# A change to a kernel

A Trainium2 kernel in raw Bass. Each change is traced through the code before it is run; then its result is given, and at the end why.

## The inputs

From the reference program:

~~~python
kernel_name = 'mk_flamingo_gated_d4_seqx_r4_c07a69'
~~~

The reference program's inputs, by name, type and shape:

~~~text
x: float32 [32, 112, 256]
ctx_1024: float32 [32, 375, 256]
mask_BxS2_bk0: bool [32, 375]
mask_BxSxS2_fk0: float32 [32, 112, 375]
mask_BxS2_bf1: bool [32, 375]
mask_BxSxS2_ik1: int32 [32, 112, 375]
g_xattn: float32 [4]
g_ffn: float32 [4]
L0_xattn_Wq: float32 [256, 256]
L0_xattn_bq: float32 [256]
L0_xattn_Wk: float32 [256, 256]
L0_xattn_bk: float32 [256]
L0_xattn_Wo: float32 [256, 256]
L0_xattn_bo: float32 [256]
L0_ffn_Wr: float32 [256, 8]
L0_ffn_norm_w: float32 [8, 256]
L0_ffn_Wg: float32 [8, 256, 512]
L0_ffn_Wu: float32 [8, 256, 512]
L0_ffn_Wd: float32 [8, 512, 256]
L0_ffn_f_norm: float32 [256]
L0_ffn_fWg: float32 [256, 128]
L0_ffn_fWu: float32 [256, 128]
L0_ffn_fWd: float32 [128, 256]
L1_ffn_ew: float32 [6, 3]
L1_ffn_act_w: float32 [6]
L1_ffn_We: float32 [20, 256, 256]
L1_ffn_be: float32 [20, 256]
L1_ffn_Wq: float32 [6, 256, 256]
L1_ffn_Wk: float32 [6, 256, 256]
L1_ffn_Wv: float32 [6, 256, 256]
L1_ffn_Wo: float32 [6, 256, 256]
L1_ffn_ln_g: float32 [256]
L1_ffn_ln_b: float32 [256]
L2_xattn_Wq: float32 [256, 256]
L2_xattn_bq: float32 [256]
L2_xattn_Wk: float32 [256, 256]
L2_xattn_bk: float32 [256]
L2_xattn_Wv: float32 [256, 256]
L2_xattn_bv: float32 [256]
L2_xattn_Wo: float32 [256, 256]
L2_xattn_bo: float32 [256]
L2_ffn_ternary_weight: int32 [256, 256]
L2_ffn_bias: float32 [256]
L2_ffn_act_scale: float32 []
L3_xattn_gamma: float32 [256]
L3_xattn_beta: float32 [256]
L3_ffn_router_w: float32 [8, 256]
L3_ffn_router_b: float32 [8]
L3_ffn_expert_weights: float32 [8, 256, 256]
~~~

## The kernel

This version passes the check below. Parts that the changes do not touch are left out, as marked.

~~~python
import concourse.bass as bass
from concourse import mybir
from itertools import count as counter
F32 = mybir.dt.float32
U32 = mybir.dt.uint32
I32 = mybir.dt.int32
U8 = mybir.dt.uint8
ALU = mybir.AluOpType
ACT = mybir.ActivationFunctionType
AX = mybir.AxisListType
B, S, D, L = 32, 112, 256, 375
P = 128
# ... lines 13 to 23 left out
def sem(nc, name):
    return nc.alloc_semaphore(f"{name}_{next(SERIAL)}")
# ... lines 26 to 153 left out
def first_attention(k, m, t):
    nc = k.nc
    CT, XR, AHEAD, LAG = 4, 4, 10, 3
    with nc.cleanup_on_exit():
# ... lines 158 to 173 left out
        q_t = sb(nc, "q_t", [P, 2, DC, S], F32)
        qbk = sb(nc, "qbk", [S, B], F32)
        mask_f = sb(nc, "mask_f", [S, 2, L], F32)
        add = sb(nc, "add", [S, 2, L], F32)
        probs = sb(nc, "probs", [S, LAG, L], F32)
        neg_top = sb(nc, "neg_top", [S, LAG], F32)
        row_sum = sb(nc, "row_sum", [S, B], F32)
        gain = sb(nc, "gain", [S, B], F32)
        probs_t = sb(nc, "probs_t", [KR, 2, KC, S], F32)
        att_t = sb(nc, "att_t", [P, 2, DC, S], F32)
        XNT, Q, SCORE, PT, ATT, OUT = 0, 1, 2, 4, 5, 6
        TOKENS, ROUTED = 10, 3 * G
        XT = 256
        LOGITS, PLACES = (k.ps[0:S, ATT, 256 + i * G * E:256 + (i + 1) * G * E] for i in range(2))
        GROUP = 4
        fill = k.queue.rearrange("(n p r) d -> n p (r d)", n=k.zero_dmas, p=P)
        names = ("stats_done mean_done eps_added rstd_done normed bias_added xn_transposed xn_t_copied q_done q_copied qbk_done mask_copied masks_done "
                 "scores_done logits_done probs_done probs_transposed probs_t_copied att_done att_copied out_done inv_done gain_done residual_done")
        s = {n: sem(nc, n) for n in names.split()}
        ctx_loaded = [sem(nc, f"ctx{j}_loaded") for j in range(NB)]
        o = Fields()
        opening_storage(k, o)
        w.wqk = o.wk[0:S, 0, :]
        weighted = o.wq[0:S, :, :]
        q = Fields()
        shared_storage(k, q, w.pad, s)
        with nc.Block() as block:
            @block.sync
            def _(sp):
                opening_loads(k, w, o, sp)
                sp.wait_ge(o.s["zeros_ready"], 1)
                for j in range(CT, B):
                    sp.wait_ge(s["scores_done"], j - CT + 1)
                    sp.dma_start(w.ctx_t[:, j % CT, :, :], k.ctx_t_dram[j]).then_inc(w.ctx_t_loaded[j % CT], 16)
                    if j == 2 * CT:
                        for t, src in ((m.f_norm[:, :], (k.inputs["L0_ffn_f_norm"])), (m.fwg[:, :, :], k.inputs["L0_ffn_fWg"]),
                                       (m.fwu[:, :, :], k.inputs["L0_ffn_fWu"]), (m.fwd[:, :], k.inputs["L0_ffn_fWd"]),
                                       (m.wr[:, :, :], k.inputs["L0_ffn_Wr"])):
                            sp.dma_start(t, src).then_inc(m.s["shared_loaded"], 16)
                    if 2 * CT < j <= 2 * CT + E:
                        sp.dma_start(m.norm[:, j - 2 * CT - 1, :], (k.inputs["L0_ffn_norm_w"][j - 2 * CT - 1])).then_inc(m.s["norms_loaded"], 16)
                    if j == CT:
                        sp.dma_start(k.x_sb[:, BODY:B, :], k.inputs["x"][:, BODY:B, :]).then_inc(k.x_rest_loaded, 16)
                    if j == 2 * NB + E:
                        load_expert(k, m, sp, 0)
                    for n in range(2 * (j - CT - 1), min(2 * (j - CT), k.zero_dmas)):
                        if j > CT:
                            sp.dma_start(fill[n], k.zeros[:, :]).then_inc(k.queue_zeroed, 16)
                for j in range(NB):
                    sp.wait_ge(ctx_loaded[j], 16 * (B // NB))
            @block.gpsimd
            def _(pool):
                def norm_scale(g):
                    cut = slice(g * GROUP, (g + 1) * GROUP)
                    pool.wait_ge(s["mean_done"], (g + 1) * GROUP)
                    pool.tensor_scalar(var_eps[:, cut], mean_var[:, cut, 1], LN_EPS, None, ALU.add).then_inc(s["eps_added"], 1)
                    pool.wait_ge(s["eps_added"], g + 1)
                    pool.tensor_tensor(rstd[:, cut], var_eps[:, cut], k.neg_half[0:S, 0:GROUP], ALU.pow).then_inc(s["rstd_done"], 1)
                def copy_mask(j):
                    if j == 0:
                        pool.wait_ge(k.pad_loaded, 16)
                    if j == 4:
                        pool.wait_ge(k.pad_rest_loaded, 16)
                    pool.tensor_copy(mask_f[:, j % 2, :], w.pad[0:S, j * L:(j + 1) * L]).then_inc(s["mask_copied"], 1)
                def masks(j):
                    u = j % 2
                    pool.wait_ge(s["mask_copied"], j + 1)
                    pool.wait_ge(s["qbk_done"], j + 1)
                    if j >= 2:
                        pool.wait_ge(s["logits_done"], j - 1)
                    pool.tensor_scalar(add[:, u, :], mask_f[:, u, :], BIG, qbk[:, j:j + 1], ALU.mult, ALU.add).then_inc(s["masks_done"], 1)
                def add_bias(j):
                    x = batch(k.x_sb, j)
                    if j == 0:
                        pool.wait_ge(o.s["gbo_done"], 1)
                    pool.wait_ge(s["normed"], j + 1)
                    pool.tensor_tensor(x, x, w.gbo[:, :], ALU.add).then_inc(s["bias_added"], 1)
                def scatter(j):
                    g, turn = divmod(j - 20, G)
                    if j == 20:
# ... lines 254 to 260 stand in the diff
                norm_scale(1)
                for j in range(B):
                    if j + 1 < B:
                        copy_mask(j + 1)
                    if j % GROUP == 2 and j // GROUP + 2 < B // GROUP:
                        norm_scale(j // GROUP + 2)
                    if j == 4:
                        pool.iota(m.iota_i[:, :], pattern=[[1, E]], base=0, channel_multiplier=0).then_inc(m.s["iota_ready"], 1)
                        pool.iota(m.base_i[:, :], pattern=[[CAPACITY, E]], base=0, channel_multiplier=0).then_inc(m.s["iota_ready"], 1)
                    add_bias(j)
                    if j + 1 < B:
                        masks(j + 1)
                    n, turn = divmod(j - 8, HB)
                    if 0 <= n and turn == 0:
                        token_half_scales(k, m, pool, n)
                    if 0 <= j - 13 and (j - 13) % G == 0:
                        token_sizes(k, m, pool, (j - 13) // G)
                    if 0 <= j - 14 and (j - 14) % G == 0:
                        token_inverses(k, m, pool, (j - 14) // G)
                    scatter(j)
                scatter(B)
                scatter(B + 1)
                pool.wait_ge(t.scattered[1], 16 * 12)
                token_half_scales(k, m, pool, GH * LAST)
                scatter(B + 2)
                scatter(B + 3)
                pool.wait_ge(t.scattered[1], 16 * 16)
                shared_scatters(k, m, t, pool)
            @block.vector
            def _(dve):
                def statistics(j):
                    if GROUP <= j < 2 * NB and j % 2 == 0:
                        dve.wait_ge(k.x_loaded[j // 2], 16)
                    if j == 2 * NB:
                        dve.wait_ge(k.x_rest_loaded, 16)
                    dve.bn_stats(stats[:, j, :], batch(k.x_sb, j)).then_inc(s["stats_done"], 1)
                    dve.wait_ge(s["stats_done"], j + 1)
                    dve.bn_aggr(mean_var[:, j, :], stats[:, j, :]).then_inc(s["mean_done"], 1)
                def norm(j):
                    dve.wait_ge(s["rstd_done"], j // GROUP + 1)
                    dve.wait_ge(s["mean_done"], j + 1)
                    if j >= XR:
                        dve.wait_ge(s["xn_transposed"], j - XR + 1)
                    dve.tensor_scalar(xn[:, j % XR, :], batch(k.x_sb, j), mean_var[:, j, 0:1], rstd[:, j:j + 1], ALU.subtract, ALU.mult).then_inc(s["normed"], 1)
                def query_bias(j):
                    if j >= 2:
                        dve.wait_ge(s["qbk_done"], j - 1)
                    dve.tensor_tensor_reduce(out=weighted[:, j % 2, :], in0=xn[:, j % XR, :], in1=w.wqk, scale=1.0, scalar=w.bqbk[:, :],
                                             op0=ALU.mult, op1=ALU.add, accum_out=qbk[:, j:j + 1]).then_inc(s["qbk_done"], 1)
                def mask_scores(j):
                    u, v = j % 2, j % LAG
                    dve.wait_ge(s["scores_done"], j + 1)
                    dve.wait_ge(s["masks_done"], j + 1)
                    if j >= LAG:
                        dve.wait_ge(s["probs_transposed"], j - LAG + 1)
                    dve.tensor_tensor_reduce(out=probs[:, v, :], in0=k.ps[0:S, SCORE + u, 0:L], in1=add[:, u, :], scale=1.0, scalar=BIG,
                                             op0=ALU.add, op1=ALU.min, accum_out=neg_top[:, v:v + 1]).then_inc(s["logits_done"], 1)
                def row_gain(j):
                    cut = slice(j, j + 1)
                    dve.wait_ge(s["probs_done"], j + 1)
                    dve.reciprocal(gain[:, cut], row_sum[:, cut]).then_inc(s["inv_done"], 1)
                    dve.wait_ge(s["inv_done"], j + 1)
                    dve.tensor_scalar(gain[:, cut], gain[:, cut], k.tg[0:S, 0:1], None, ALU.mult).then_inc(s["gain_done"], 1)
                def residual(j):
                    x = batch(k.x_sb, j)
                    dve.wait_ge(s["gain_done"], j + 1)
                    dve.wait_ge(s["bias_added"], j + 1)
                    dve.wait_ge(s["out_done"], j + 1)
                    dve.scalar_tensor_tensor(x, k.ps[0:S, OUT + j % 2, 0:D], gain[:, j:j + 1], x, ALU.mult, ALU.add).then_inc(s["residual_done"], 1)
                def out_statistics(j):
                    dve.wait_ge(s["residual_done"], j + 1)
                    dve.bn_stats(m.stats[:, j, :], batch(k.x_sb, j)).then_inc(m.s["stats_done"], 1)
                def out_mean(j):
                    dve.wait_ge(m.s["stats_done"], j + 1)
                    dve.bn_aggr(m.mean_var[:, j, :], m.stats[:, j, :]).then_inc(m.s["mean_done"], 1)
                opening_vectors(k, w, o, s, dve, query_bias)
                for j in range(B + LAG + 1):
                    if j == 0:
                        for i in range(GROUP, 2 * GROUP):
                            statistics(i)
# ... lines 341 to 455 left out
            def _(pe):
# ... lines 457 to 500 left out
                def token_logits(b):
                    g, i = divmod(b, G)
                    n, at = divmod(b, HB)
# ... lines 504 to 509 left out
                    for c in range(DC):
                        mm = pe.matmul(LOGITS[:, i * E:(i + 1) * E], t.xr_t[n][:, c, at * S:(at + 1) * S], m.wr[:, c, :], start=c == 0, stop=c == DC - 1)
# ... lines 512 to 948 left out
PS = PAIR * S
# ... lines 950 to 969 left out
    net.be = sb(nc, "be", [P, EDGES, DC], F32)
# ... lines 971 to 983 left out
E, F, F4, TOP_K, CAPACITY = 8, 512, 128, 2, 1024
FC = F // P
G = NB
GH = 2
HB = G // GH
HS = HB * S
ROWS = E * CAPACITY
# ... lines 991 to 995 left out
def mixture_weights(k, w):
# ... lines 997 to 1007 left out
    w.counts = sb(nc, "counts", [S, E], F32)
    w.stats = sb(nc, "stats", [S, B, 6], F32)
    w.mean_var = sb(nc, "mean_var", [S, B, 2], F32)
    w.var_eps = sb(nc, "var_eps", [S, B], F32)
    w.rstd = sb(nc, "rstd", [S, B], F32)
    w.r_inv = sb(nc, "r_inv", [S, B], F32)
    w.xr_scale = sb(nc, "xr_scale", [S, B], F32)
    w.fetch_at = sb(nc, "fetch_at", [S, TOP_K, B], U32)
    w.coef = sb(nc, "coef", [S, TOP_K, B], F32)
    w.wg, w.wu, w.wd = [], [], []
    expert_slot(k, w)
    w.expert_loaded = [sem(nc, f"expert{e}_loaded") for e in range(E)]
    names = ("shared_loaded norms_loaded iota_ready gate_scaled up_scaled stats_done mean_done vars_scaled xr_scales_done sizes_done vars_shifted "
             "token_rstd_done r_invs_done")
    w.s = {n: sem(nc, n) for n in names.split()}
def expert_slot(k, w):
    w.wg.append(sb(k.nc, "wg", [P, DC, F], F32))
    w.wu.append(sb(k.nc, "wu", [P, DC, F], F32))
    w.wd.append(sb(k.nc, "wd", [P, FC, D], F32))
def token_half_scales(k, w, pool, n):
    cut = slice(n * HB, (n + 1) * HB)
    pool.wait_ge(w.s["mean_done"], (n + 1) * HB)
    pool.tensor_scalar(w.var_eps[:, cut], w.mean_var[:, cut, 1], 1.0 + RMS_EPS, LN_EPS * RMS_EPS, ALU.mult, ALU.add).then_inc(w.s["vars_scaled"], 1)
    pool.wait_ge(w.s["vars_scaled"], n + 1)
    pool.tensor_tensor(w.xr_scale[:, cut], w.var_eps[:, cut], k.neg_half[0:S, 0:HB], ALU.pow).then_inc(w.s["xr_scales_done"], 1)
def token_sizes(k, w, pool, g):
    cut = slice(g * G, (g + 1) * G)
    pool.wait_ge(w.s["vars_scaled"], GH * (g + 1))
    pool.tensor_tensor(w.r_inv[:, cut], w.var_eps[:, cut], k.half[0:S, 0:G], ALU.pow).then_inc(w.s["sizes_done"], 1)
    pool.wait_ge(w.s["xr_scales_done"], GH * (g + 1))
    pool.wait_ge(w.s["sizes_done"], g + 1)
    pool.tensor_scalar(w.var_eps[:, cut], w.mean_var[:, cut, 1], LN_EPS, None, ALU.add).then_inc(w.s["vars_shifted"], 1)
def token_inverses(k, w, pool, g):
    cut = slice(g * G, (g + 1) * G)
    pool.wait_ge(w.s["vars_shifted"], g + 1)
    pool.tensor_tensor(w.rstd[:, cut], w.var_eps[:, cut], k.neg_half[0:S, 0:G], ALU.pow).then_inc(w.s["token_rstd_done"], 1)
    pool.wait_ge(w.s["token_rstd_done"], g + 1)
    pool.tensor_tensor(w.r_inv[:, cut], w.r_inv[:, cut], w.rstd[:, cut], ALU.mult).then_inc(w.s["r_invs_done"], 1)
def routing_storage(k, w, net):
    nc = k.nc
    t = Fields()
    homes = (net.wq, net.wqh, net.wkh, net.wv)
    t.xr = [home[0:S].rearrange("p n c d -> p (n c) d")[:, 0:G, :] for home in homes]
    spare = net.wo[:, :, :, :].rearrange("p n c d -> p (n c d)")
    rests = [home[:, :, :, :].rearrange("p n c d -> p (n c d)")[:, G * D:G * D + DC * HS] for home in homes]
    rests += [spare[:, h * DC * HS:(h + 1) * DC * HS] for h in range(GH)]
    t.xr_t = [rest.rearrange("p (c s) -> p c s", c=DC) for rest in rests]
    taken = [GH * DC * HS]
    def piece(*dims):
        size = 1
        for d in dims:
            size *= d
        at = spare[0:S, taken[0]:taken[0] + size]
        taken[0] += size
        if len(dims) == 1:
            return at
        names = "abcd"[:len(dims)]
        return at.rearrange(f"p ({' '.join(names)}) -> p {' '.join(names)}", **dict(zip(names[1:], dims[1:])))
    t.logits = piece(G, E)
    t.top = piece(G)
    t.exps = piece(G, E)
    t.total = piece(G)
    t.probs = piece(G, E)
    t.best = piece(G, 8)
    t.best_at = piece(G, 8).bitcast(U32)
    t.best_f = piece(G, 8)
    t.route = piece(TOP_K, G, E)
    t.routes = piece(G, E)
    t.group_count = piece(E)
    t.place = piece(G, E)
    t.late = piece(G, E)
    t.picked = piece(2, TOP_K, G, E)
    t.row_late = piece(2, TOP_K, G)
    t.put_f = piece(TOP_K, G)
    t.put_at = piece(B // G, TOP_K, G).bitcast(U32)
    t.over = piece(G)
    t.kept = piece(G)
    t.shared_coef = piece(B // G, G)
    t.coef_sum = piece(G)
    t.self_gain = piece(G)
# ... lines 1088 to 1094 stand in the diff
    t.steps += 1
    ins.then_inc(t.s["dve_step"], 1)
    dve.wait_ge(t.s["dve_step"], t.steps)
def each(col, width):
    return col.unsqueeze(2).broadcast_to([S, G, width])
def token_norm(k, w, t, dve, x):
    g, j = divmod(x, G)
    dve.wait_ge(w.s["xr_scales_done"], x // HB + 1)
    dve.tensor_scalar(t.xr[g][:, j, :], k.x_sb[:, x, :], w.mean_var[:, x, 0:1], w.xr_scale[:, x:x + 1], ALU.subtract, ALU.mult).then_inc(t.s["normed"], 1)
def token_shift(k, w, t, dve, g, at):
    cut = slice(g * G, (g + 1) * G)
    dve.wait_ge(t.s["logits_done"], G * (g + 1))
    dve.wait_ge(w.s["r_invs_done"], g + 1)
    dve.tensor_tensor(t.logits, at.rearrange("p (g e) -> p g e", g=G), each(w.r_inv[:, cut], E), ALU.mult).then_inc(t.s["logits_taken"], 1)
    dve.wait_ge(t.s["logits_taken"], g + 1)
    linked(t, dve, dve.tensor_reduce(t.top, t.logits, AX.X, ALU.max))
    dve.tensor_tensor(t.logits, t.logits, each(t.top, E), ALU.subtract).then_inc(t.s["logits_read"], 1)
def token_exp(k, t, act, g):
    act.wait_ge(t.s["logits_read"], g + 1)
    act.activation(t.exps, t.logits, ACT.Exp).then_inc(t.s["exps_done"], 1)
def token_pick(k, w, t, dve, g):
    dve.wait_ge(t.s["exps_done"], g + 1)
    linked(t, dve, dve.tensor_reduce(t.total, t.exps, AX.X, ALU.add))
    linked(t, dve, dve.reciprocal(t.total, t.total))
    linked(t, dve, dve.tensor_tensor(t.probs, t.exps, each(t.total, E), ALU.mult))
    for j in range(G):
        ins = dve.max(t.best[:, j, :], t.probs[:, j, :])
    linked(t, dve, ins)
    for j in range(G):
        ins = dve.max_index(t.best_at[:, j, :], t.best[:, j, :], t.probs[:, j, :])
    linked(t, dve, ins)
    linked(t, dve, dve.tensor_copy(t.best_f, t.best_at))
    for r in range(TOP_K):
        ins = dve.tensor_tensor(t.route[:, r, :, :], w.iota[:, :].unsqueeze(1).broadcast_to([S, G, E]), each(t.best_f[:, :, r], E), ALU.is_equal)
    linked(t, dve, ins)
    dve.tensor_tensor(t.routes, t.route[:, 0, :, :], t.route[:, 1, :, :], ALU.add).then_inc(t.s["routes_done"], 1)
    dve.wait_ge(t.s["routes_done"], g + 1)
    dve.tensor_reduce(t.group_count, t.routes.rearrange("p g e -> p e g"), AX.X, ALU.add)
def token_places(k, w, t, pe, g, at):
    pe.wait_ge(t.s["routes_done"], g + 1)
    if g:
        pe.wait_ge(t.s["places_read"], g)
    pe.matmul(at, k.tri[0:S, 0:S], t.routes.rearrange("p g e -> p (g e)"), start=True, stop=False)
    pe.matmul(at.rearrange("p (g e) -> p g e", g=G), k.ones[0:S, 0:S], w.counts[:, :].unsqueeze(1).broadcast_to([S, G, E]), start=False, stop=False)
    for j in range(G - 1):
        mm = pe.matmul(at[:, (j + 1) * E:G * E].rearrange("p (g e) -> p g e", e=E), k.ones[0:S, 0:S],
                       t.routes[:, j, :].unsqueeze(1).broadcast_to([S, G - 1 - j, E]), start=False, stop=j == G - 2)
    mm.then_inc(t.s["places_done"], 1)
def token_rows(k, w, t, dve, g, at):
    dve.wait_ge(t.s["places_done"], g + 1)
    place_ps = at.rearrange("p (g e) -> p g e", g=G)
    dve.tensor_scalar(t.late, place_ps, float(CAPACITY), None, ALU.is_ge)
    ins = dve.scalar_tensor_tensor(t.place, place_ps, float(CAPACITY - 1), w.base[:, :].unsqueeze(1).broadcast_to([S, G, E]), ALU.min, ALU.add)
    linked(t, dve, ins)
    dve.tensor_tensor(w.counts[:, :], w.counts[:, :], t.group_count, ALU.add).then_inc(t.s["places_read"], 1)
    for i, v in enumerate((t.place, t.late)):
        for r in range(TOP_K):
            ins = dve.tensor_tensor(t.picked[:, i, r, :, :], t.route[:, r, :, :], v, ALU.mult)
    linked(t, dve, ins)
# ... lines 1154 to 1165 stand in the diff
    for r in range(TOP_K):
        dve.tensor_copy(w.fetch_at[:, r, cut], t.row_late[:, 0, r, :])
    linked(t, dve, dve.tensor_tensor(t.over, t.row_late[:, 1, 0, :], t.row_late[:, 1, 1, :], ALU.max))
    dve.tensor_scalar(t.shared_coef[:, g, :], t.over, tg, None, ALU.mult)
    linked(t, dve, dve.tensor_scalar(t.kept, t.over, -1.0, 1.0, ALU.mult, ALU.add))
    linked(t, dve, dve.tensor_scalar(t.kept, t.kept, tg, None, ALU.mult))
    for r in range(TOP_K):
        ins = dve.tensor_tensor(w.coef[:, r, cut], t.best[:, :, r], t.kept, ALU.mult)
    linked(t, dve, ins)
    linked(t, dve, dve.tensor_tensor(t.coef_sum, w.coef[:, 0, cut], w.coef[:, 1, cut], ALU.add))
    linked(t, dve, dve.tensor_scalar(t.coef_sum, t.coef_sum, tg, None, ALU.add))
    linked(t, dve, dve.tensor_tensor(t.self_gain, t.coef_sum, w.r_inv[:, cut], ALU.mult))
def token_self(k, t, dve, x):
    g, j = divmod(x, G)
    at = k.x_sb[:, x, :]
    dve.scalar_tensor_tensor(at, t.xr[g][:, j, :], t.self_gain[:, j:j + 1], at, ALU.mult, ALU.add).then_inc(t.s["self_added"], 1)
def shared_storage(k, q, pad, free):
    nc = k.nc
    q.last_t = sb(nc, "last_t", [P, GH, DC, HS], F32)
    q.gated = sb(nc, "gated", [P, GH, HS], F32)
    q.hidden = pad[:, 0:4 * 2 * GH * HS].bitcast(F32).rearrange("p (u h s) -> p u h s", u=2, h=GH)
    q.free = free
    q.XT, q.GATE, q.UP, q.LOGITS_BANK, q.DOWN = 0, 2, 3, 4, 6
    q.LOGITS = k.ps[0:S, q.LOGITS_BANK, 0:G * E]
# ... lines 1190 to 1208 stand in the diff
        g, h = divmod(n, GH)
        if n == 0:
            dve.wait_ge(q.free["mask_copied"], B)
        dve.wait_ge(s["gated_done"], n + 1)
        dve.wait_ge(s["up_done"], n + 1)
        if g >= 2:
            dve.wait_ge(s["down_done"], HB // 2 * (n - 3))
        dve.tensor_tensor(q.hidden[:, g % 2, h, :], q.gated[:, h, :], k.ps[:, q.UP, 0:HS], ALU.mult).then_inc(s["hidden_done"], 1)
    def add_shared(n):
        g, h = divmod(n, GH)
        for j in range(h * HB, (h + 1) * HB):
            x = k.x_sb[:, g * G + j, :]
            pair, u = divmod(g * G + j, 2)
            if u == 0:
                dve.wait_ge(s["down_done"], pair + 1)
            dve.wait_ge(t.s["self_added"], g * G + j + 1)
            dve.scalar_tensor_tensor(x, k.ps[0:S, q.DOWN + pair % 2, u * D:(u + 1) * D], t.shared_coef[:, g, j:j + 1], x,
                                     ALU.mult, ALU.add).then_inc(s["added"], 1)
    def add_selves(g):
        for x in range(G * g, G * (g + 1)):
            token_self(k, t, dve, x)
    hide(0)
    token_rows(k, w, t, dve, LAST - 1, PLACES)
    for x in range(B - HB, B):
        token_norm(k, w, t, dve, x)
    token_gains(k, w, t, dve, LAST - 1)
    hide(1)
    add_shared(0)
    token_shift(k, w, t, dve, LAST, q.LOGITS)
    token_pick(k, w, t, dve, LAST)
    hide(2)
    add_shared(1)
    token_rows(k, w, t, dve, LAST, PLACES)
    hide(3)
    add_shared(2)
    hide(4)
    add_selves(LAST - 1)
    token_gains(k, w, t, dve, LAST)
    add_shared(3)
    hide(5)
    add_shared(4)
    add_selves(LAST)
    hide(6)
    add_shared(5)
    hide(7)
    add_shared(6)
    add_shared(7)
def shared_scalars(k, t, q, act):
    s = q.s
    def copy(n):
        h, c = divmod(n, DC)
        act.wait_ge(s["last_transposed"], n + 1)
        act.activation(q.last_t[:, h, c, :], k.ps[:, q.XT + n % 2, 0:HS], ACT.Copy).then_inc(s["last_copied"], 1)
    def gelu(n):
        act.wait_ge(s["gate_done"], n + 1)
        if n >= 2:
            act.wait_ge(s["hidden_done"], n - 1)
        act.activation(q.gated[:, n % GH, :], k.ps[:, q.GATE, 0:HS], ACT.Gelu).then_inc(s["gated_done"], 1)
    gelu(0)
    copy(0)
    copy(1)
    gelu(1)
    copy(2)
    copy(3)
    token_exp(k, t, act, LAST)
    for n in range(2, GH * (LAST + 1)):
        gelu(n)
def shared_products(k, w, t, q, pe, PLACES):
    s = q.s
    xr_t = t.xr_t + [q.last_t[:, h, :, :] for h in range(GH)]
    def transpose(n):
        h, c = divmod(n, DC)
        if n == 0:
            pe.wait_ge(q.free["xn_t_copied"], B)
            pe.wait_ge(t.s["xt_copied"], G * LAST)
        if n == 1:
            pe.wait_ge(q.free["q_copied"], B)
        if n >= 2:
            pe.wait_ge(s["last_copied"], n - 1)
        for i in range(HB):
            pe.wait_ge(t.s["normed"], G * LAST + h * HB + i + 1)
            mm = pe.transpose(k.ps[:, q.XT + n % 2, i * S:(i + 1) * S], t.xr[LAST][:, h * HB + i, c * P:(c + 1) * P], k.ident[0:S, 0:S])
# ... lines 1291 to 1300 left out
    def gate_and_up(n):
# ... lines 1302 to 1305 left out
        if n >= GH * LAST:
            pe.wait_ge(s["last_copied"], DC * (n - GH * LAST + 1))
# ... lines 1308 to 1329 left out
    pe.wait_ge(t.s["logits_taken"], LAST)
    pe.wait_ge(q.free["att_copied"], B)
    token_places(k, w, t, pe, LAST - 1, PLACES)
# ... lines 1333 to 1341 left out
    token_places(k, w, t, pe, LAST, PLACES)
    down(2)
    for n in range(4, GH * (LAST + 1)):
        gate_and_up(n)
        down(n - 1)
    down(GH * (LAST + 1) - 1)
def run_experts(k, w, net):
    nc = k.nc
    UNITS_E = CAPACITY // UR
    N = E * UNITS_E
# ... lines 1352 to 1486 left out
def gathered_attention(k, w, net):
# ... lines 1488 to 1492 left out
    EDGE_RING, FIRST, PRODUCTS = 6, 6, 3 * NODES
# ... lines 1494 to 1496 left out
    with nc.cleanup_on_exit():
        mask_in = sb(nc, "mask_in", [S, MR, 2, L], F32)
        ctx_t = sb(nc, "ctx_t", [P, CT, DC, L], F32)
        fetched = sb(nc, "fetched", [S, FR, TOP_K, D], F32)
# ... lines 1501 to 1518 left out
        OUT_BIAS = PRODUCTS * DC
# ... lines 1520 to 1530 left out
        with nc.Block() as block:
# ... lines 1532 to 1562 left out
            def _(pool):
                def fetch(j):
                    if j >= FR:
                        pool.wait_ge(s["added"], TOP_K * (j - FR + 1))
                    for r in range(TOP_K):
# ... lines 1568 to 1586 left out
            def _(dve):
                def add_fetched(j):
                    x = batch(k.x_sb, j)
                    dve.wait_ge(fetch_loaded[j % FR], 16 * TOP_K * (j // FR + 1))
                    for r in range(TOP_K):
                        if r:
                            dve.wait_ge(s["added"], TOP_K * j + r)
                        dve.scalar_tensor_tensor(x, fetched[:, j % FR, r, :], w.coef[:, r, j:j + 1], x, ALU.mult, ALU.add).then_inc(s["added"], 1)
                def statistics(j):
                    dve.wait_ge(s["added"], TOP_K * (j + 1))
# ... lines 1597 to 1728 left out
            def _(pe):
# ... lines 1730 to 1764 left out
                def multiply_half(q, a):
# ... lines 1766 to 1775 left out
                    at = q * DC + a
                    for m in range(DC):
                        mm = pe.matmul(k.ps[:, BIAS, at:at + 1], raw[:, c, m, a * P:(a + 1) * P], net.be_s[:, c, i, m:m + 1],
# ... lines 1779 to 1781 left out
                def multiply_out_biases():
                    pe.wait_ge(s["biases_copied"], 3)
                    for c in range(NODES):
                        for a in range(DC):
                            at = OUT_BIAS + c * DC + a
                            for m in range(DC):
                                mm = pe.matmul(k.ps[:, BIAS, at:at + 1], net.wo[:, c, m, a * P:(a + 1) * P], net.bv[:, c, m:m + 1], start=m == 0, stop=m == DC - 1)
# ... lines 1789 to 1818 left out
UNITS = H2 // UNIT
# ... lines 1820 to 1833 left out
def searched_network(k, w, m):
    nc = k.nc
    edges = searched_edges()
    with nc.cleanup_on_exit():
# ... lines 1838 to 1884 left out
        with nc.Block() as block:
# ... lines 1886 to 2097 left out
            def _(pe):
# ... lines 2099 to 2183 left out
                def attend(m):
# ... lines 2185 to 2188 left out
                    for b in range(PAIR):
                        pe.wait_ge(s["probs_t_copied"], PAIR * m + b + 1)
                        for h in range(HEADS):
                            rows = slice(h % 4 * HD, (h % 4 + 1) * HD)
                            at = h // 4 * PS + b * S
                            mm = pe.matmul(k.ps[rows, EVEN, at:at + S], v[:, m % 3, b, h * HD:(h + 1) * HD], probs_t[:, b, h, :],
# ... lines 2195 to 2257 left out
def many_headed_attention(k, w, f):
    nc = k.nc
    with nc.cleanup_on_exit():
# ... lines 2261 to 2281 left out
        N = B * UNITS
        FIRST, LAST = -UNITS, N + UNITS + 1
# ... lines 2284 to 2287 left out
        with nc.Block() as block:
# ... lines 2289 to 2331 left out
            def _(dve):
# ... lines 2333 to 2394 left out
                for n in range(FIRST, LAST):
# ... lines 2396 to 2420 left out
            def _(act):
# ... lines 2422 to 2455 left out
                for n in range(FIRST, LAST):
# ... lines 2457 to 2480 left out
            def _(pe):
# ... lines 2482 to 2580 left out
                for n in range(FIRST, LAST):
# ... lines 2582 to 2610 left out
def ternary_layer(k, f, e, r):
# ... lines 2612 to 2615 left out
    with nc.cleanup_on_exit():
# ... lines 2617 to 2623 left out
        with nc.Block() as block:
# ... lines 2625 to 2704 left out
            def _(pe):
                def transpose(p):
# ... lines 2707 to 2709 left out
                    for u in range(2):
                        for a in range(DC):
                            at = (u * DC + a) * S
                            mm = pe.transpose(k.ps[:, XT + p % 2, at:at + S], whole[:, p % 2, u, a * P:(a + 1) * P], k.ident[0:S, 0:S])
# ... lines 2714 to 2720 left out
                def multiply(p):
# ... lines 2722 to 2724 left out
                    for u in range(2):
                        for c in range(DC):
                            at = (u * DC + c) * S
                            mm = pe.matmul(k.ps[0:S, OUT + p % OUTS, u * D:(u + 1) * D], steps_t[:, p % 3, at:at + S], f.w_t[:, c, :], start=False, stop=u == 1 and c == DC - 1)
                    mm.then_inc(s["out_done"], 1)
                pipeline(PAIRS, [(transpose, 0), (add_bias, 1), (multiply, 1)])
def routed_layer(k, r):
    nc = k.nc
    with nc.cleanup_on_exit():
# ... lines 2734 to 2750 left out
        TWO = 2
# ... lines 2752 to 2754 left out
        with nc.Block() as block:
# ... lines 2756 to 2768 left out
            def _(dve):
# ... lines 2770 to 2828 left out
                def add_experts(j):
                    for e in range(0, E3, TWO):
                        for t in range(TWO):
                            for u in range(2):
# ... lines 2833 to 2840 left out
                                at = (j // 2 * (E3 // TWO) + e // TWO) * 2 + u
                                dve.scalar_tensor_tensor(x, k.ps[:, Y + at % YB, t * D:(t + 1) * D], weight[:, j + u, e + t:e + t + 1], x,
# ... lines 2843 to 2887 left out
            def _(pe):
# ... lines 2889 to 2891 left out
                def experts(j):
                    for e in range(0, E3, TWO):
                        for u in range(2):
                            at = (j // 2 * (E3 // TWO) + e // TWO) * 2 + u
                            if at >= YB:
                                before = at - YB
                                pair, w = divmod(before, E3)
                                pe.wait_ge(s["added"], pair * E3 * 2 + (w // 2 * TWO + TWO - 1) * 2 + w % 2 + 1)
                            for c in range(DC):
                                mm = pe.matmul(k.ps[:, Y + at % YB, :], xn_t[:, c, (j + u) * P:(j + u + 1) * P], r.we[:, c, e:e + TWO, :].rearrange("p e d -> p (e d)"),
# ... lines 2902 to 2918 left out
def build(nc, k):
    k.nc = nc
    with nc.cleanup_on_exit(), nc.allow_non_contiguous_dma(reason="bias vectors as columns"):
# ... lines 2922 to 2930 left out
        k.queue = nc.dram_tensor("queue", (ROWS, D), F32).ap()
        k.outputs = nc.dram_tensor("outputs", (ROWS, D), F32).ap()
        k.zeros = sb(nc, "zeros", [P, 2 * D], F32)
        k.zero_dmas = ROWS // (2 * P)
# ... lines 2935 to 3031 left out
~~~

## The check

Each version is built for the chip and then run in the instruction-level simulator with its race detector on. The run must end, and the outputs must be finite and agree with the reference within bounds. A version can fail by a data race, a semaphore race, a deadlock, NaN or inf, wrong values, a read of memory that it has not written, or a refusal by the build. The simulator fills memory that was never written with NaN and refuses most reads of bytes that still belong to an earlier tile.

## Change 1, to the kernel above

~~~diff
--- before.py
+++ after.py
@@ -254,7 +254,7 @@
                         pool.wait_ge(k.queue_zeroed, k.zero_dmas * 16)
                     if 0 <= g < 2:
                         for n in (2 * turn, 2 * turn + 1):
-                            token_scatter(k, t, pool, g, n)
+                            token_scatter(k, t, pool, g, n, t.scattered[g])
                 opening_constants(k, w, o, s, pool)
                 copy_mask(0)
                 masks(0)
@@ -1088,7 +1088,8 @@
     assert taken[0] <= NODES * DC * D
     names = ("normed transposed xt_copied logits_done logits_taken logits_read exps_done routes_done places_done places_read dve_step put_ready self_added")
     t.s = {n: sem(nc, n) for n in names.split()}
-    t.scattered = [sem(nc, f"scattered{g}") for g in range(B // G)]
+    t.scattered = [sem(nc, f"scattered{g}") for g in range(B // G - 2)]
+    t.tail_landed = [sem(nc, f"tail_landed{i}") for i in range(4)]
     t.steps = 0
     return t
 def linked(t, dve, ins):
@@ -1154,12 +1155,12 @@
     linked(t, dve, dve.tensor_reduce(t.row_late, t.picked, AX.X, ALU.add))
     linked(t, dve, dve.scalar_tensor_tensor(t.put_f, t.row_late[:, 1, :, :], DROPPED, t.row_late[:, 0, :, :], ALU.mult, ALU.add))
     dve.tensor_copy(t.put_at[:, g, :, :], t.put_f).then_inc(t.s["put_ready"], 1)
-def token_scatter(k, t, pool, g, n):
+def token_scatter(k, t, pool, g, n, landed):
     j, r = divmod(n, TOP_K)
     if n == 0:
         pool.wait_ge(t.s["put_ready"], g + 1)
     pool.indirect_dma_start(k.queue[:, :], bass.IndirectOffsetOnAxis(ap=t.put_at[:, g, r, j:j + 1], axis=0), t.xr[g][:, j, :], None,
-                            bounds_check=ROWS - 1, oob_is_err=False).then_inc(t.scattered[g], 16)
+                            bounds_check=ROWS - 1, oob_is_err=False).then_inc(landed, 16)
 def token_gains(k, w, t, dve, g):
     cut = slice(g * G, (g + 1) * G)
     tg = k.tg[0:S, 4:5]
@@ -1190,19 +1191,23 @@
     names = "last_transposed last_copied gate_done gated_done up_done hidden_done down_done added"
     q.s = {n: sem(nc, n) for n in names.split()}
 LAST = B // G - 1
+UNDER_WAY, TAIL_SEMS = 3, 4
 def shared_scatters(k, w, t, pool):
     token_half_scales(k, w, pool, GH * (LAST + 1) - 1)
     for g in (LAST - 1, LAST):
         for n in range(G * TOP_K):
-            token_scatter(k, t, pool, g, n)
+            at = (g - LAST + 1) * G * TOP_K + n
+            if at >= UNDER_WAY:
+                pool.wait_ge(t.tail_landed[(at - UNDER_WAY) % TAIL_SEMS], 16 * ((at - UNDER_WAY) // TAIL_SEMS + 1))
+            token_scatter(k, t, pool, g, n, t.tail_landed[at % TAIL_SEMS])
             if g == LAST - 1 and n == 3:
                 token_sizes(k, w, pool, LAST)
             elif g == LAST - 1 and n == 7:
                 token_inverses(k, w, pool, LAST)
-            if n % 4 == 3:
-                pool.wait_ge(t.scattered[g], 16 * (n + 1))
-    for g in range(LAST + 1):
+    for g in range(LAST - 1):
         pool.wait_ge(t.scattered[g], 16 * G * TOP_K)
+    for i in range(TAIL_SEMS):
+        pool.wait_ge(t.tail_landed[i], 16 * 2 * G * TOP_K // TAIL_SEMS)
 def shared_vectors(k, w, t, q, dve, PLACES):
     s = q.s
     def hide(n):
~~~

### Trace

1. The diff, in order.
   - `scatter(j)` passes `t.scattered[g]` as a sixth argument.
   - `routing_storage` cuts `t.scattered` to `B // G - 2` semaphores and adds `t.tail_landed`, four semaphores.
   - `token_scatter` gains the parameter `landed` and increments it by 16 in place of `t.scattered[g]`.
   - Two module constants appear: `UNDER_WAY, TAIL_SEMS = 3, 4`.
   - `shared_scatters` numbers its scatters with `at`, waits before each one from the fourth on, increments `t.tail_landed[at % TAIL_SEMS]`, and drops the wait after every fourth scatter.
   - Its closing waits cover `range(LAST - 1)` of `scattered` and all four of `tail_landed`.

2. Constants. The passing code waits for `t.scattered[1]` at `16 * 16` as the completion of group 1, and its closing wait is `16 * G * TOP_K`. With `TOP_K` = 2 that gives G = 8. Then B // G = 4, LAST = 3, HB = 4, and a group has 16 scatters. `t.scattered` now has 2 entries, indices 0 and 1.

3. Does any printed line index `t.scattered` at 2 or 3? `scatter(j)` guards with `if 0 <= g < 2`. The pool body waits on `t.scattered[1]` twice. The closing loop is `range(LAST - 1)`, so 0 and 1. `shared_scatters` no longer names `t.scattered[2]` or `[3]` for a scatter. No printed use runs past the list. Both printed callers of `token_scatter` pass six arguments.

4. Numbering. `at = (g - LAST + 1) * G * TOP_K + n`. For g = 2 this is 0*16 + n, so 0 to 15. For g = 3 it is 16 + n, so 16 to 31. There is no gap and no repeat.

5. First trips.
   - at = 0, 1, 2: no wait; semaphores 0, 1, 2 each get a pending 16.
   - at = 3: wait `tail_landed[0] >= 16*(0//4+1)` = 16, then scatter onto semaphore 3.
   - at = 4: wait `tail_landed[1] >= 16`, then scatter onto semaphore 0. The earlier user of semaphore 0, at = 0, was awaited before at = 3.

6. Middle and last trips.
   - at = 16: at - 3 = 13, semaphore 1, value 16*(3+1) = 64. Semaphore 1 has served at = 1, 5, 9, 13, four transfers, total 64. The scatter goes on semaphore 0, whose last user at = 12 was awaited before at = 15.
   - at = 31: at - 3 = 28, semaphore 0, value 16*8 = 128. Semaphore 0 has served 0, 4, ..., 28, eight transfers, 128. The scatter goes on semaphore 3, whose user 27 was awaited before at = 30.

7. Can one of these waits be met by mixed increments? The Trainium skill's page on DMA warns that with two transfers in flight on one semaphore, a threshold can pass through the later transfer's early increments, and asks for one semaphore per in-flight slot. Here the same semaphore is used again at at + 4, and the pool queue has waited for `at` before issuing at + 3. So at each wait only the awaited transfer is pending on that semaphore, and its value is the full total of everything issued to it. Three in flight over four semaphores leaves one spare, so the question closes on both sides.

8. Closing waits. `16 * 2 * G * TOP_K // TAIL_SEMS` evaluates left to right: 16*2*8*2 = 512, then // 4 = 128. Each semaphore gets 32/4 = 8 increments of 16, which is 128. The threshold is reachable and complete. Transfers 29, 30 and 31, never awaited in the loop, are on semaphores 1, 2 and 3 and are covered. Groups 0 and 1 still wait for 256 each. All writes to `k.queue` have therefore landed before the pool program leaves the block.

9. Was the removed wait protecting anything else? In the old code, all of group 2's scatters landed before group 3's first. Now 13, 14 and 15 may be under way when 16 is issued, except that at = 16 first waits for 13. The sources are `t.xr[2]` and `t.xr[3]`, different `homes`, and the offsets are `t.put_at[:, g, r, j:j+1]`, a separate slice per g. DVE writes `t.put_at[:, 3]` in `token_rows(LAST)`, away from slice 2. `token_self` only reads `t.xr`. `token_norm` for x in B - HB..B writes `t.xr[3]`, not group 2. No source is overwritten under a pending scatter.

10. Do the destination rows collide? A row is expert base plus place; counts run over groups, so kept rows differ. Late ones get `DROPPED` added and are meant to fall beyond `ROWS - 1` under `bounds_check`. Groups 0 and 1 in the passing code already scatter two per trip with no wait between, so unordered scatters to `k.queue` occur with the same distinct rows. The zero fill is ordered by the wait on `k.queue_zeroed` at j == 20, untouched.

11. Does `put_at` get read before being written? At n == 0 the wait `put_ready >= g + 1` remains, 3 for at = 0 and 4 for at = 16; later scatters of the group follow it in the same pool queue. The new wait for at = 16 stands in front of it and depends on transfer 13 alone.

12. Deadlock. A new wait depends only on a DMA issued earlier by the same pool queue. Pool then reaches `token_sizes(LAST)` after n = 3 and `token_inverses(LAST)` after n = 7, both in group 2. DVE's `token_shift(LAST)` waits for `r_invs_done >= 4`, set by the latter, before `token_rows(LAST)` sets `put_ready` to 4, which pool needs only at at = 16. `put_ready` 3 comes from `token_rows(LAST - 1)`, ahead of that. No cycle.

13. Descriptor load on the pool queue. The old loop let up to 4 scatters of the tail be pending; the new one lets 3. `t.scattered[1] >= 16 * 16` still stands before `shared_scatters`. The ring pressure does not rise.

14. Semaphore supply. Old: 4. New: 2 + 4 = 6, so two more of the 256 on the core, of which some are reserved. The printed lists of this phase are 24 in `s`, 8 in `ctx_loaded`, 13 + 8 in m, 13 + 6 in t and 8 in q, 80 together. The left-out ones cannot be counted. `UNDER_WAY` and `TAIL_SEMS` are module names resolved at call time, and no printed line redefines them.

15. Weighing. Index range, thresholds, reuse distance and final drain all agree. The riskiest new access is reuse of a tail semaphore four scatters later, closed by `pool.wait_ge(t.tail_landed[(at - UNDER_WAY) % TAIL_SEMS], ...)` one trip before the reuse. The forecast is that the version passes, the remaining doubt lying in left-out lines that might use `t.scattered[2]` or `[3]`.

Verdict before the run: it passes the check (chance of passing: 94 in 100).

### Result

The version passed the check. It also gave the right result on a Trainium2 chip.

## Why change 1 passed

A near version failed with a semaphore race:

~~~text
SemaphoreRace: Pool (I-628) waits for semaphore $180 scattered2_129 >= 16, which can be met by Pool (I-619) (incremented it to 16) and also by Pool (I-625) (incremented it to 48): on hardware the wait may pass after either.
~~~

From that version to this one (the hunks that bear on the fault; one other is left out):

~~~diff
--- before.py
+++ after.py
@@ -1089,5 +1089,6 @@
     names = ("normed transposed xt_copied logits_done logits_taken logits_read exps_done routes_done places_done places_read dve_step put_ready self_added")
     t.s = {n: sem(nc, n) for n in names.split()}
-    t.scattered = [sem(nc, f"scattered{g}") for g in range(B // G)]
+    t.scattered = [sem(nc, f"scattered{g}") for g in range(B // G - 2)]
+    t.tail_landed = [sem(nc, f"tail_landed{i}") for i in range(4)]
     t.steps = 0
     return t
@@ -1155,10 +1156,10 @@
     linked(t, dve, dve.scalar_tensor_tensor(t.put_f, t.row_late[:, 1, :, :], DROPPED, t.row_late[:, 0, :, :], ALU.mult, ALU.add))
     dve.tensor_copy(t.put_at[:, g, :, :], t.put_f).then_inc(t.s["put_ready"], 1)
-def token_scatter(k, t, pool, g, n):
+def token_scatter(k, t, pool, g, n, landed):
     j, r = divmod(n, TOP_K)
     if n == 0:
         pool.wait_ge(t.s["put_ready"], g + 1)
     pool.indirect_dma_start(k.queue[:, :], bass.IndirectOffsetOnAxis(ap=t.put_at[:, g, r, j:j + 1], axis=0), t.xr[g][:, j, :], None,
-                            bounds_check=ROWS - 1, oob_is_err=False).then_inc(t.scattered[g], 16)
+                            bounds_check=ROWS - 1, oob_is_err=False).then_inc(landed, 16)
 def token_gains(k, w, t, dve, g):
     cut = slice(g * G, (g + 1) * G)
@@ -1191,18 +1192,21 @@
     q.s = {n: sem(nc, n) for n in names.split()}
 LAST = B // G - 1
-UNDER_WAY = 3
+UNDER_WAY, TAIL_SEMS = 3, 4
 def shared_scatters(k, w, t, pool):
     token_half_scales(k, w, pool, GH * (LAST + 1) - 1)
     for g in (LAST - 1, LAST):
         for n in range(G * TOP_K):
-            if n >= UNDER_WAY:
-                pool.wait_ge(t.scattered[g], 16 * (n - UNDER_WAY + 1))
-            token_scatter(k, t, pool, g, n)
+            at = (g - LAST + 1) * G * TOP_K + n
+            if at >= UNDER_WAY:
+                pool.wait_ge(t.tail_landed[(at - UNDER_WAY) % TAIL_SEMS], 16 * ((at - UNDER_WAY) // TAIL_SEMS + 1))
+            token_scatter(k, t, pool, g, n, t.tail_landed[at % TAIL_SEMS])
             if g == LAST - 1 and n == 3:
                 token_sizes(k, w, pool, LAST)
             elif g == LAST - 1 and n == 7:
                 token_inverses(k, w, pool, LAST)
-    for g in range(LAST + 1):
+    for g in range(LAST - 1):
         pool.wait_ge(t.scattered[g], 16 * G * TOP_K)
+    for i in range(TAIL_SEMS):
+        pool.wait_ge(t.tail_landed[i], 16 * 2 * G * TOP_K // TAIL_SEMS)
 def shared_vectors(k, w, t, q, dve, PLACES):
     s = q.s
~~~

The easiest place to break was the wait that lets the next tail scatter go while two others are still under way. `shared_scatters` waits for `at - UNDER_WAY` on `t.tail_landed[(at - UNDER_WAY) % TAIL_SEMS]`, with three under way over four semaphores. Before at = 4 reuses semaphore 0, the wait at at = 3 has already required 16 there. At every wait the threshold is therefore all that has been issued to that semaphore: 64 on semaphore 1 before at = 16, and 128 on each in the closing loop.

The near version put the group's scatters on one semaphore and waited with `pool.wait_ge(t.scattered[g], 16 * (n - UNDER_WAY + 1))`. At n = 3 that asks for 16 while up to 48 is pending. The message says so: I-628 waits for `scattered2_129 >= 16`, which I-619 (to 16) or I-625 (to 48) can meet. These are likely the scatters n = 0 and n = 2.

The message supplies the checker's rule. The DMA skill page supplies the hardware reason: up to 16 engines increment separately, so a wait for the oldest of several unordered transfers in flight needs a semaphore that the later ones do not increment. In the starting kernel, `pool.wait_ge(t.scattered[g], 16 * (n + 1))` asked for the full issued total, which no subset can meet.

The trace in hindsight. The forecast was right. Step 7 decided it: the scatter at `at` is awaited before at + 3 is issued, so its semaphore has nothing else pending when at + 4 takes it. Steps 5, 6 and 8 give the numbers, which recount correctly: 64 for semaphore 1 before at = 16, 128 for semaphore 0 before at = 31, and 512 // 4 = 128 at the end. Step 14 rested partly on left-out semaphore declarations and step 15 on possible unseen uses of `t.scattered[2]` or `[3]`. The result settles both, since the version built and ran. The chip run also gave the right result, though one run does not cover every completion order.

To carry over. When a change lets several DMAs be in flight and waits for the oldest, check that each increment of its semaphore that the wait does not count is ordered after that wait or after the increments it counts. With a ring of semaphores, check that the slot's next increment is ordered after the wait for its last user or after that user's own increment.
